# A change to a kernel

A Trainium2 kernel in raw Bass. Each change is traced through the code before it is run; then its result is given, and at the end why.

## The inputs

The reference program's inputs, by name, type and shape:

~~~text
L0_attn_hidden_states: float32 [8, 512, 128]
L0_attn_Wq: float32 [128, 128]
L0_attn_bq: float32 [128]
L0_attn_Wk: float32 [128, 128]
L0_attn_bk: float32 [128]
L0_attn_Wv: float32 [128, 128]
L0_attn_bv: float32 [128]
L0_attn_Wo: float32 [128, 128]
L0_attn_bo: float32 [128]
L0_attn_lambda_q1: float32 [16]
L0_attn_lambda_k1: float32 [16]
L0_attn_lambda_q2: float32 [16]
L0_attn_lambda_k2: float32 [16]
L0_attn_ln_w: float32 [128]
L0_attn_ln_b: float32 [128]
L0_ffn_W1: float32 [8, 128, 512]
L0_ffn_b1: float32 [8, 512]
L0_ffn_W2: float32 [8, 512, 128]
L0_ffn_b2: float32 [8, 128]
~~~

## The kernel

This version passes the check below. Parts that the changes do not touch are left out, as marked.

~~~python
import concourse.bass as bass
from concourse import mybir
from contextlib import ExitStack
F32 = mybir.dt.float32
BF16 = mybir.dt.bfloat16
I32 = mybir.dt.int32
ALU = mybir.AluOpType
ACT = mybir.ActivationFunctionType
AX = mybir.AxisListType
P = 128
B, S, D = 8, 512, 128
HEADS, HD = 8, 16
HALF = HEADS // 2
C = S // P
NT = B * C
EXP = 8
FF = 4 * D
FC = FF // P
FT = NT + (EXP * (P - 1)) // P
LAM_INIT = 0.8
OUT_SCALE = 1.0 - LAM_INIT
EPS = 1e-5
SCALE = 1.0 / HD ** 0.5
PARTS = 3
Q_PART = [0, 1, 2, 0, 1, 0]
K_PART = [0, 0, 0, 1, 1, 2]
MAX_ROW = len(Q_PART) * HD
KROWS = MAX_ROW + PARTS
VW = 32
STK = 3
PR = 8
T_B2, T_W1, T_B1 = 0, D, D + FF
TW = D + FF + FC
LAG = 24
LN_GROUPS = ((0, 1), (1, 4), (4, 8))
POOL_NORM = (6, 7)
STATS_AT = (-60, -59, -58, -57, -55, -54, -52, -50)
SHIFT_AT = (-58.5, -56.5, -49)
NORM_AT = (-58, -56, -55.8, -55.6, -48.5, -48.4, -48.6, -48.3)
FOLD_QK_AT = -61
QKV_AT = (-57.9, 4, 40, 72, 104, 136, 168, 200)
FIRST_PROJECT = (-49.6, -49.5)
FIRST_SPLIT = (-49.4, -49.3)
FIRST_STACK = (-49.2, -49.1, -48.9, -48.8)
ROUTE_AT = (-47, -46, -40.5)
TOKENS_AT = -45
ROWS_AT = (-44, -43, -43.9, -42.9)
POOL_ROWS = (2, 3)
INVERT_AT = -40
W2_AT = -48.35
B1_AT = -49.45
TABLE_AT = -40.2
FFN_FIRST = 6.0
FFN_PACE = 5.3
H1, D0, D1 = 1.01, 3.3, 3.85
TT = 1.5
EXP_OFF, PV_OFF = 0.2, 3.5
GATHER_PACE = 3.9
Z_SLACK = 4
FOLD_AT = 9
GATE_STEPS = 4
POOL_FINISH = (5, 6)
DVE_FINISH = tuple(b for b in range(B) if b not in POOL_FINISH)
FINISH_AT = (8.1, 8.2, 12.1, 12.2, 14.5, 8.1, 8.2, 18)
ROW_GROUPS = 4
RING = 3
WB = 3
XS = 3
def schedule():
    steps = []
    def at(time, *step):
        steps.append((time, len(steps), step))
    for b in range(B):
        at(STATS_AT[b], "stats", b)
        at(NORM_AT[b], "norm", b)
        at(NORM_AT[b] + 0.01, "store_xn", b)
        qkv = QKV_AT[b]
        at(qkv, "transpose_x", b)
# ... lines 79 to 111 left out
    for q in range(ROW_GROUPS):
        at(ROWS_AT[q], "rows", q)
    at(INVERT_AT, "invert")
    t = FFN_FIRST
    for f in range(FT):
        at(t - 6, "load_tile", f)
        at(t - TT, "turn_tile", f)
        at(t, "hidden", f, 0)
        at(t + H1, "hidden", f, 1)
        at(t + D0, "down_first", f)
        at(t + D1, "down", f)
        at(t + D1 + 0.5, "store_tile", f)
        t += FFN_PACE
    at(t + 1, "reload_x")
    for b in range(B):
        at(t + 2 + GATHER_PACE * b, "gather", b)
    last = 32 * B + LAG
    at(last + 4.5, "gate")
    for b in range(B):
        at(last + FINISH_AT[b], "finish", b)
    return [s for _, _, s in sorted(steps)]
def gated_attention_moe(nc, x, wq, bq, wk, bk, wv, bv, wo, bo, lq1, lk1, lq2, lk2,
                        ln_w, ln_b, w1, b1, w2, b2, out):
    steps = schedule()
    uses, fills = {}, {}
    for s in steps:
        if s == ("route", 1) or s[0] in ("invert", "transpose_x", "project", "values", "turn_max", "turn_o", "turn_z",
                                         "project_o", "bias_o", "b1", "turn_tile", "down_first", "hidden"):
            uses[s] = len(set(uses.values()))
        elif s[0] == "down":
            uses[s] = uses[("down_first", s[1])]
        if s in uses and s[0] != "down_first":
            fills[s] = len(fills) + 1
    x_v = x.rearrange("b (p c) d -> b p c d", c=C)
    out_v = out.rearrange("b (p c) d -> b p c d", c=C)
    xn_rows = nc.dram_tensor("xn_rows", (NT * P, D), F32, kind="Internal").ap()
    sorted_y = nc.dram_tensor("sorted_y", (FT * P, D), F32, kind="Internal").ap()
    ctx = ExitStack()
    with ctx:
        def sb(name, shape, dt=F32):
            return ctx.enter_context(nc.sbuf_tensor(name, shape, dt))
        def bank(name):
            return ctx.enter_context(nc.psum_tensor(name, [P, 512], F32))
        def sem(name):
            return ctx.enter_context(nc.semaphore(name))
        ident = sb("ident", [P, P])
        before = sb("before", [P, P])
        ones = sb("ones", [P, P])
        iota_bf = sb("iota_bf", [P, P], BF16)
        row_of = sb("row_of", [P, 1])
        iota = sb("iota", [P, 40])
        neg_half = sb("neg_half", [P, NT])
        wq_sb = sb("wq_sb", [P, D])
# ... lines 165 to 186 left out
        yg = xn
# ... lines 188 to 225 left out
        tiles_of = sb("tiles_of", [P, EXP])
        tile_end = sb("tile_end", [P, EXP])
        tile_base = sb("tile_base", [P, EXP])
        base = sb("base", [P, EXP])
        slot_f = sb("slot_f", [P, NT])
        slot = sb("slot", [P, NT], I32)
        texp_f = sb("texp_f", [P, FT])
        texp = sb("texp", [P, FT], I32)
        inverse = sb("inverse", [P, FT], I32)
        inverse_f = sb("inverse_f", [P, FT])
        xs = sb("xs", [P, XS, D])
        xsT = sb("xsT", [P, 2, P])
        pair = sb("pair", [P, WB, 2 * TW])
        x_again = table[:, 0:NT * D].rearrange("p (t d) -> p t d", d=D)
        hT = sb("hT", [P, 2, 2 * FC, P])
        work = hT[:, :, :, :].rearrange("p a k n -> p (a k n)")
        cmp = work[:, 0:512]
        onehot = work[:, 512:768].rearrange("p (e t) -> p e t", e=EXP)
        seen = work[:, 768:1024].rearrange("p (e t) -> p e t", e=EXP)
        zeros = work[:, 1024:1024 + EXP * NT]
        in_tile = work[:, 1280:1280 + NT * FT // 2].bitcast(BF16).rearrange("p (t f) -> p t f", f=FT)
        slot_row_i = work[:, 1904:1904 + NT].bitcast(I32)
        slot_tile_i = work[:, 1936:1936 + NT].bitcast(I32)
        slot_row = work[:, 1968:1968 + NT]
        slot_tile = work[:, 2000:2000 + NT]
        iota_i = work[:, 1280:1280 + P].bitcast(I32)
        row_of_i = work[:, 1408:1409].bitcast(I32)
        flat_pair = pair[:, :, :].rearrange("p a w -> p (a w)")
        at_row = flat_pair[:, 0:NT * P // 2].bitcast(BF16).rearrange("p (t r) -> p t r", r=P)
        token = (flat_pair[:, NT * P // 2:NT * P // 2 + NT * FT].bitcast(BF16)
                 .rearrange("p (t k f) -> p t k f", k=2, f=FT))
        y_sb = sb("y_sb", [P, 2, D])
        score_bank = [bank("score0"), bank("score1")]
        exp_bank = [bank("exp0"), bank("exp1")]
        pv_bank = bank("pv_bank")
        ring = [bank(f"ring{i}") for i in range(RING)]
        consts_ready = sem("consts_ready")
        iota_ready = sem("iota_ready")
        dve_consts = sem("dve_consts")
        small_loaded = sem("small_loaded")
        expert_loaded = sem("expert_loaded")
# ... lines 267 to 307 left out
        zT_ready = sem("zT_ready")
        s_ready = sem("s_ready")
        xn_stored = sem("xn_stored")
        slots_ready = sem("slots_ready")
        at_row_ready = sem("at_row_ready")
        pool_row_ready = sem("pool_row_ready")
        token_ready = sem("token_ready")
        slots_split = sem("slots_split")
        inverse_ready = sem("inverse_ready")
        count_ready = sem("count_ready")
        seen_ready = sem("seen_ready")
        texp_ready = sem("texp_ready")
        tile_loaded = [sem(f"tile_loaded{i}") for i in range(XS)]
        pair_loaded = [sem(f"pair_loaded{i}") for i in range(WB)]
        xsT_ready = sem("xsT_ready")
        hid_ready = [sem(f"hid_ready{j}") for j in range(2)]
        y_ready = sem("y_ready")
        y_stored = [sem(f"y_stored{i}") for i in range(2)]
        gathered = [sem(f"gathered{b}") for b in range(B)]
        gate_ready = sem("gate_ready")
        out_ready = sem("out_ready")
        pool_out_ready = sem("pool_out_ready")
        out_stored = sem("out_stored")
        dve_chain = sem("dve_chain")
        pool_chain = sem("pool_chain")
        act_chain = sem("act_chain")
        block = ctx.enter_context(nc.Block())
        def row(ap):
            return ap.rearrange("(a n) -> a n", a=1)
        SMALL = 6
        def finish(eng, ops, b, link):
            eng.wait_ge(gate_ready, b * GATE_STEPS // B + 1)
            eng.wait_ge(x_reloaded[b], 16)
            eng.wait_ge(s_ready, b + 1)
            tok = slice(C * b, C * b + C)
            link(ops.tensor_tensor(s_sb[:, tok, :], s_sb[:, tok, :], yg[:, tok, :], ALU.mult))
            return ops.tensor_tensor(s_sb[:, tok, :], s_sb[:, tok, :], x_again[:, tok, :], ALU.add)
        def find_rows(eng, ops, q):
            eng.wait_ge(slots_split, 1)
            for t in range(NT // ROW_GROUPS * q, NT // ROW_GROUPS * (q + 1)):
                last = ops.tensor_scalar(at_row[:, t, :], iota_bf[:, :], slot_row[:, t:t + 1], None, ALU.is_equal)
            return last
        @block.sync
        def _(sp):
            def load_x(b):
                sp.dma_start(xin[:, C * b:C * b + C, :], x_v[b]).then_inc(x_loaded[b], 16)
# ... lines 354 to 362 left out
            sp.dma_start(tab[:, 0:EXP, T_B2:T_B2 + D],
                         b2.unsqueeze(0).to_broadcast([P, EXP, D])).then_inc(expert_loaded, 16)
            sp.dma_start(tab[:, EXP, T_B2:T_B2 + D], b2[0:1].to_broadcast([P, D])).then_inc(expert_loaded, 16)
            sp.dma_start(wv_sb[:, :], wv).then_inc(small_loaded, 16)
            sp.dma_start(bv_sb[:, :], row(bv).to_broadcast([P, D])).then_inc(small_loaded, 16)
            sp.dma_start(wo_sb[:, :], wo).then_inc(small_loaded, 16)
            sp.dma_start(bo_sb[:, :], row(bo).to_broadcast([P, D])).then_inc(small_loaded, 16)
            sp.dma_start(lnw_sb[:, :], ln_w.rearrange("(p a) -> p a", a=1)).then_inc(small_loaded, 16)
            sp.dma_start(lnb_sb[:, :], ln_b.rearrange("(p a) -> p a", a=1)).then_inc(small_loaded, 16)
            def stack(queue, b, j):
                i, half = divmod(j, 2)
                dst, order = ((qs, Q_PART), (ks, K_PART))[i]
                for blk in range(3 * half, 3 * half + 3):
                    queue.dma_start(dst[blk * HD:(blk + 1) * HD, b % STK, :, :],
                                    parts[:, i, order[blk], :]).then_inc(stacked[b % STK], 16)
            for s in steps:
                kind = s[0]
                if kind == "stack":
                    b, j = s[1:]
                    sp.wait_ge(low_ready, 2 * b + j // 2 + 1)
                    if b >= STK:
                        sp.wait_ge(exp_done, 32 * (b - STK + 1))
                    stack(sp, b, j)
                elif kind == "store_xn":
                    b = s[1]
                    sp.wait_ge(xn_ready[b], 1)
                    sp.dma_start(xn_rows.rearrange("(p t) d -> p t d", t=NT)[:, C * b:C * b + C, :],
                                 xn[:, C * b:C * b + C, :]).then_inc(xn_stored, 16)
                elif kind == "ones":
                    sp.wait_ge(dve_consts, 1)
                    for slot_b in range(STK):
                        sp.dma_start(ks[MAX_ROW:KROWS, slot_b, :, :],
                                     ones_bf[:, :].unsqueeze(1).to_broadcast([PARTS, HEADS, S])).then_inc(ones_stacked, 16)
                elif kind == "load_w2":
                    for e in range(EXP):
                        sp.dma_start(w2_tab[:, e, :, :],
                                     w2[e].rearrange("(c p) n -> p c n", p=P)).then_inc(w2_loaded, 16)
                    sp.dma_start(w2_tab[:, EXP, :, :],
                                 w2[0].rearrange("(c p) n -> p c n", p=P)).then_inc(w2_loaded, 16)
                elif kind == "turn_max":
# ... lines 403 to 407 left out
                elif kind == "load_tile":
                    f = s[1]
                    if f == 0:
                        sp.wait_ge(texp_ready, 1)
                        sp.wait_ge(inverse_ready, 1)
                        sp.wait_ge(table_ready, 1)
                        sp.wait_ge(b1_ready, 1)
                    if f >= WB:
                        sp.wait_ge(y_ready, f - WB + 1)
                    e = sp.value_load(texp[0:1, f:f + 1], min_val=0, max_val=EXP - 1)
                    sp.dma_start(pair[:, f % WB, :], table[:, bass.ds(e * TW, 2 * TW)]).then_inc(pair_loaded[f % WB], 16)
                elif kind == "store_tile":
                    f = s[1]
                    sp.wait_ge(y_ready, f + 1)
                    sp.dma_start(sorted_y[f * P:(f + 1) * P, :], y_sb[:, f % 2, :]).then_inc(y_stored[f % 2], 16)
                elif kind == "reload_x":
                    for i in range(WB):
                        sp.wait_ge(pair_loaded[i], 16 * len(range(i, FT, WB)))
                    for b in range(B):
                        sp.dma_start(x_again[:, C * b:C * b + C, :], x_v[b]).then_inc(x_reloaded[b], 16)
                elif kind == "finish":
                    b = s[1]
                    if b in POOL_FINISH:
                        sp.wait_ge(pool_out_ready, POOL_FINISH.index(b) + 1)
# ... lines 432 to 436 left out
        def _(pool):
            chain = [0]
            def link(ins):
                chain[0] += 1
                ins.then_inc(pool_chain, 1)
                pool.wait_ge(pool_chain, chain[0])
            g = nc.gpsimd
            link(g.memset(ident[:, :], 0.0))
# ... lines 445 to 456 left out
            for s in steps:
                kind = s[0]
                if kind == "shift":
                    first, end = LN_GROUPS[s[1]]
                    tok = slice(C * first, C * end)
                    pool.wait_ge(stats_ready, end)
                    link(g.tensor_scalar(var_eps[:, tok], mv[:, tok, 1], EPS, None, ALU.add))
                    g.tensor_tensor(rstd[:, tok], var_eps[:, tok], neg_half[:, 0:C * (end - first)],
                                    ALU.pow).then_inc(rstd_ready, 1)
                elif kind == "norm" and s[1] in POOL_NORM:
                    b = s[1]
                    pool.wait_ge(shift_ready, 1 + [b >= end for _, end in LN_GROUPS].index(False))
                    for t in range(C * b, C * b + C):
                        last = g.tensor_scalar(xn[:, t, :], xin[:, t, :], rstd[:, t:t + 1], shift[:, t:t + 1],
                                               ALU.mult, ALU.add)
                    last.then_inc(xn_ready[b], 1)
                elif kind == "rows" and s[1] in POOL_ROWS:
                    find_rows(pool, g, s[1]).then_inc(pool_row_ready, 1)
                elif kind == "table":
                    pool.wait_ge(expert_loaded, 16 * 5)
                    tab = table[:, :].rearrange("p (e w) -> p e w", e=EXP + 1)
                    g.tensor_tensor(tab[:, 0:EXP, T_B2:T_B2 + D], tab[:, 0:EXP, T_B2:T_B2 + D],
                                    tab[:, 1:EXP + 1, T_B2:T_B2 + D], ALU.add).then_inc(table_ready, 1)
                elif kind == "load_tile":
                    f = s[1]
                    if f == 0:
                        pool.wait_ge(inverse_ready, 1)
                        pool.wait_ge(xn_stored, 16 * B)
                    if f >= XS:
                        pool.wait_ge(xsT_ready, f - XS + 1)
                    pool.indirect_dma_start(
                        xs[:, f % XS, :], None, xn_rows,
                        bass.IndirectOffsetOnAxis(ap=inverse[:, f:f + 1], axis=0)).then_inc(tile_loaded[f % XS], 16)
                elif kind == "split" and s[1] == 0:
                    i = s[2]
                    pool.wait_ge(mid_ready, i + 1)
                    g.tensor_tensor(parts[:, i, 2, :], rest[:, i, :], parts[:, i, 1, :],
                                    ALU.subtract).then_inc(low_ready, 1)
                elif kind == "split" and s[1] >= 2:
                    b, i = s[1:]
                    n = 2 * b + i
                    pool.wait_ge(rest_ready, n + 1)
                    if b >= 1:
                        pool.wait_ge(stacked[(b - 1) % STK], 12 * 16 * ((b - 1) // STK + 1))
                    g.tensor_copy(parts[:, i, 1, :], rest[:, i, :]).then_inc(mid_ready, 1)
                    pool.wait_ge(mid_ready, n + 1)
                    g.tensor_tensor(parts[:, i, 2, :], rest[:, i, :], parts[:, i, 1, :],
                                    ALU.subtract).then_inc(low_ready, 1)
                elif kind == "norm_o":
                    b = s[1]
                    pool.wait_ge(stats_o_ready, b + 1)
                    if b >= 1:
                        pool.wait_ge(z_ready, b)
                    link(g.tensor_scalar(var_eps_o[:, :], mv_o[:, :, 1], EPS, None, ALU.add))
                    link(g.tensor_tensor(rstd_o[:, :], var_eps_o[:, :], neg_half[:, 0:C], ALU.pow))
                    link(g.tensor_scalar(shift_o[:, :], mv_o[:, :, 0], -1.0, None, ALU.mult))
                    g.tensor_tensor(shift_o[:, :], shift_o[:, :], rstd_o[:, :], ALU.mult).then_inc(rstd_o_ready, 1)
                elif kind == "finish" and s[1] in POOL_FINISH:
                    finish(pool, g, s[1], link).then_inc(pool_out_ready, 1)
                elif kind == "gather":
                    if s[1] == 0:
                        for i in range(2):
                            pool.wait_ge(y_stored[i], 16 * len(range(i, FT, 2)))
                        pool.wait_ge(slots_ready, 1)
                    for t in range(C * s[1], C * s[1] + C):
                        pool.indirect_dma_start(
                            yg[:, t, :], None, sorted_y,
                            bass.IndirectOffsetOnAxis(ap=slot[:, t:t + 1], axis=0)).then_inc(gathered[t // C], 16)
        @block.scalar
        def _(act):
            a = nc.scalar
            act.dma_start(wq_sb[:, :], wq).then_inc(qk_loaded, 16)
            act.dma_start(wk_sb[:, :], wk).then_inc(qk_loaded, 16)
            for i, vec in enumerate((bq, bk)):
                act.dma_start(qk_bias[:, i:i + 1], vec.rearrange("(h d) -> d h", d=HD),
                              allow_slow_non_contiguous=True).then_inc(qk_loaded, 16)
            act.dma_start(lams[:, 0, :], row(lq1).to_broadcast([P, HD])).then_inc(lam_dots, 16)
            act.dma_start(lams[:, 1, :], row(lq2).to_broadcast([P, HD])).then_inc(lam_dots, 16)
            act.dma_start(lams[:, 2, :], row(lk1).to_broadcast([P, HD])).then_inc(lam_dots, 16)
            act.dma_start(lams[:, 3, :], row(lk2).to_broadcast([P, HD])).then_inc(lam_dots, 16)
            act.dma_start(b1_rows[:, :], b1.rearrange("e (c p) -> (e c) p", p=P)).then_inc(b1_loaded, 16)
            for s in steps:
                kind = s[0]
                shared = ring[uses[s] % RING] if s in uses else None
                if kind == "fold_qk":
                    act.wait_ge(qk_loaded, 16 * 4)
                    for i, w in enumerate((wq_sb, wk_sb)):
                        last = a.activation(wqk[:, i, :].rearrange("p (d h) -> p h d", d=HD),
                                            w[:, :].rearrange("p (h d) -> p h d", d=HD), ACT.Copy)
                    last.then_inc(qk_folded, 1)
                elif kind == "transpose_x" and s[1] == 0:
                    act.wait_ge(shared_filled, fills[s])
                    a.activation(xT[:, 0, :], shared[:, :], ACT.Copy).then_inc(xT_ready, 1)
                elif kind == "norm" and s[1] not in POOL_NORM:
                    b = s[1]
                    act.wait_ge(shift_ready, 1 + [b >= end for _, end in LN_GROUPS].index(False))
                    for t in range(C * b, C * b + C):
                        last = a.activation(xn[:, t, :], xin[:, t, :], ACT.Identity,
                                            bias=shift[:, t:t + 1], scale=rstd[:, t:t + 1])
                    last.then_inc(xn_ready[b], 1)
                elif kind == "fold":
                    act.wait_ge(lam_dots, 65)
                    a.activation(lam_exp[:, :], lam_dot[:, :], ACT.Exp).then_inc(lam_exps, 1)
                elif kind == "project":
                    b, i = s[1:]
                    act.wait_ge(shared_filled, fills[s])
                    if b == 0:
                        act.wait_ge(qk_loaded, 16 * 4)
                    if b >= 1:
                        act.wait_ge(stacked[(b - 1) % STK], 12 * 16 * ((b - 1) // STK + 1))
                    a.activation(parts[:, i, 0, :], shared[:, :], ACT.Identity,
                                 bias=qk_bias[:, i:i + 1]).then_inc(high_ready, 1)
                elif kind == "split" and s[1] < 2:
                    b, i = s[1:]
                    act.wait_ge(rest_ready, 2 * b + i + 1)
                    a.activation(parts[:, i, 1, :], rest[:, i, :], ACT.Copy).then_inc(mid_ready, 1)
                elif kind == "exp":
                    n = s[1]
                    act.wait_ge(exp_filled, n + 1)
                    if n >= PR:
                        act.wait_ge(pv_done, (n - PR) // 4 + 1)
                    a.activation(probs[:, n % PR, :], exp_bank[n % 2][:, :], ACT.Exp,
                                 scale=SCALE).then_inc(exp_done, 1)
                elif kind == "copy_o":
                    grp = s[1]
                    act.wait_ge(pv_done, 4 * grp + 4)
                    if grp >= 2:
                        act.wait_ge(shared_filled, fills[("turn_o", grp - 2)])
                    a.activation(oT[:, grp % 2, :], pv_bank[:, :], ACT.Copy).then_inc(o_copied, 1)
                elif kind == "turn_z":
                    act.wait_ge(shared_filled, fills[s])
                    if s[1] >= 1:
                        act.wait_ge(s_ready, s[1])
                    a.activation(zT[:, :], shared[:, :], ACT.Copy).then_inc(zT_ready, 1)
                elif kind == "hidden" and s[2] == 0:
                    f = s[1]
                    act.wait_ge(shared_filled, fills[s])
                    if f >= 2:
                        act.wait_ge(shared_filled, fills[("down", f - 2)])
                    for c in range(FC):
                        last = a.activation(hT[:, f % 2, c, :], shared[:, c * P:(c + 1) * P], ACT.Relu,
                                            bias=pair[:, f % WB, T_B1 + c:T_B1 + c + 1])
                    last.then_inc(hid_ready[0], 1)
                elif kind == "gate":
                    for b in range(B):
                        act.wait_ge(gathered[b], 16 * C)
                    for q in range(GATE_STEPS):
                        part = yg[:, NT // GATE_STEPS * q:NT // GATE_STEPS * (q + 1), :]
                        a.activation(part, part, ACT.Silu, scale=0.5).then_inc(gate_ready, 1)
        @block.vector
        def _(dve):
            v = nc.vector
            chain = [0]
            def link(ins):
                chain[0] += 1
                ins.then_inc(dve_chain, 1)
                dve.wait_ge(dve_chain, chain[0])
            v.memset(ones_bf[:, :], 1.0)
            v.memset(zeros, 0.0)
            link(v.memset(va[:, :, :, :, HD:VW], 0.0))
            v.memset(va[:, :, :, :, HD:HD + 1], 1.0).then_inc(dve_consts, 1)
            def fold():
                dve.wait_ge(lam_dots, 64)
                link(v.tensor_tensor(lam_prod[:, :, :], lams[:, 0:2, :], lams[:, 2:4, :], ALU.mult))
                v.tensor_reduce(lam_dot[:, :], lam_prod[:, :, :], AX.X, ALU.add).then_inc(lam_dots, 1)
                dve.wait_ge(lam_exps, 1)
                link(v.tensor_tensor(neg_lam[:, :], lam_exp[:, 1:2], lam_exp[:, 0:1], ALU.subtract))
                link(v.tensor_scalar(neg_lam[:, :], neg_lam[:, :], -LAM_INIT, None, ALU.add))
                dve.wait_ge(small_loaded, 16 * SMALL)
                w = HALF * HD
# ... lines 627 to 631 left out
                v.tensor_scalar(lnb_wide[:, :], ones[:, :], lnb_sb[:, 0:1], OUT_SCALE,
                                ALU.mult, ALU.mult).then_inc(folded, 1)
            def count_groups():
                dve.wait_ge(iota_ready, 1)
                two = cmp[:, 0:2 * NT].rearrange("p (t k) -> p t k", k=2)
                link(v.tensor_tensor(two, xin[:, :, 0:2], rstd[:, :].unsqueeze(2).to_broadcast([P, NT, 2]), ALU.mult))
                link(v.tensor_tensor(two, two, shift[:, :].unsqueeze(2).to_broadcast([P, NT, 2]), ALU.add))
                link(v.tensor_tensor(v01[:, :], two[:, :, 0], two[:, :, 1], ALU.add))
                link(v.scalar_tensor_tensor(v_abs[:, :], v01[:, :], -1.0, v01[:, :], ALU.mult, ALU.max))
                c3 = cmp[:, 0:NT * 15].rearrange("p (t k) -> p t k", k=15)
                link(v.tensor_tensor(c3, v_abs[:, :].unsqueeze(2).to_broadcast([P, NT, 15]),
                                     iota[:, 1:16].unsqueeze(1).to_broadcast([P, NT, 15]), ALU.is_ge))
                link(v.tensor_reduce(n_abs[:, :], c3, AX.X, ALU.add))
                link(v.tensor_scalar(sign[:, :], v01[:, :], 0.0, 2.0, ALU.is_ge, ALU.mult))
                link(v.scalar_tensor_tensor(h[:, :], sign[:, :], -1.0, n_abs[:, :], ALU.add, ALU.mult))
                v.tensor_scalar(wrap[:, 0, :], h[:, :], 0.0, 8.0, ALU.is_lt, ALU.mult)
                v.tensor_scalar(wrap[:, 1, :], h[:, :], -8.0, 8.0, ALU.is_lt, ALU.mult)
                link(v.tensor_scalar(wrap[:, 2, :], h[:, :], 8.0, -8.0, ALU.is_ge, ALU.mult))
                for i in range(3):
                    link(v.tensor_tensor(h[:, :], h[:, :], wrap[:, i, :], ALU.add))
                link(v.tensor_tensor(onehot[:, :, :], h[:, :].unsqueeze(1).to_broadcast([P, EXP, NT]),
                                     iota[:, 0:EXP].unsqueeze(2).to_broadcast([P, EXP, NT]), ALU.is_equal))
                v.tensor_reduce(count[:, :], onehot[:, :, :], AX.X, ALU.add).then_inc(count_ready, 1)
                flat = work[:, 768:1024]
                link(v.tensor_tensor_scan(flat, work[:, 512:768], zeros,
                                          0.0, ALU.add, ALU.add))
                v.tensor_tensor(seen[:, :, :], seen[:, :, :], onehot[:, :, :], ALU.subtract).then_inc(seen_ready, 1)
            def make_slots(fill, shared):
# ... lines 660 to 662 left out
                link(v.tensor_tensor(c2, tile_base[:, :].unsqueeze(2).to_broadcast([P, EXP, NT]),
                                     iota[:, 0:NT].unsqueeze(1).to_broadcast([P, EXP, NT]), ALU.is_gt))
                link(v.tensor_reduce(tiles_of[:, :], c2, AX.X, ALU.add))
                link(v.tensor_tensor_scan(tile_end[:, :], tiles_of[:, :], zeros[:, 0:EXP], 0.0, ALU.add, ALU.add))
                link(v.tensor_tensor(tile_base[:, :], tile_end[:, :], tiles_of[:, :], ALU.subtract))
                v.scalar_tensor_tensor(base[:, :], tile_base[:, :], float(P), shared[:, 0:EXP],
                                       ALU.mult, ALU.add).then_inc(counts_read, 1)
                dve.wait_ge(counts_read, 1)
                dve.wait_ge(seen_ready, 1)
                link(v.tensor_tensor(base[:, :], base[:, :], seen[:, :, 0], ALU.subtract))
                link(v.tensor_tensor(seen[:, :, :], seen[:, :, :],
                                     base[:, :].unsqueeze(2).to_broadcast([P, EXP, NT]), ALU.add))
                link(v.tensor_tensor(seen[:, :, :], seen[:, :, :], onehot[:, :, :], ALU.mult))
                link(v.tensor_reduce(slot_f[:, :], seen[:, :, :].rearrange("p e t -> p t e"), AX.X, ALU.add))
                v.tensor_copy(slot[:, :], slot_f[:, :]).then_inc(slots_ready, 1)
                dve.wait_ge(slots_ready, 1)
                v.tensor_scalar(slot_row_i, slot[:, :], P - 1, None, ALU.bitwise_and)
                link(v.tensor_scalar(slot_tile_i, slot[:, :], 7, None, ALU.logical_shift_right))
                v.tensor_copy(slot_row, slot_row_i)
                v.tensor_copy(slot_tile, slot_tile_i).then_inc(slots_split, 1)
            def find_tokens():
                dve.wait_ge(slots_split, 1)
                link(v.tensor_tensor(in_tile, slot_tile.unsqueeze(2).to_broadcast([P, NT, FT]),
                                     iota[:, 0:FT].unsqueeze(1).to_broadcast([P, NT, FT]), ALU.is_equal))
                v.tensor_tensor(token[:, :, 0, :], in_tile,
                                iota[:, 0:NT].unsqueeze(2).to_broadcast([P, NT, FT]), ALU.mult)
                v.tensor_scalar(token[:, :, 1, :], in_tile, row_of[:, 0:1], None, ALU.mult).then_inc(token_ready, 1)
            def tile_experts():
                c1 = cmp[:, 0:FT * (EXP - 1)].rearrange("p (f e) -> p f e", e=EXP - 1)
                link(v.tensor_tensor(c1, iota[:, 0:FT].unsqueeze(2).to_broadcast([P, FT, EXP - 1]),
                                     tile_base[:, 1:EXP].unsqueeze(1).to_broadcast([P, FT, EXP - 1]), ALU.is_ge))
                link(v.tensor_reduce(texp_f[:, :], c1, AX.X, ALU.add))
                v.tensor_copy(texp[:, :], texp_f[:, :]).then_inc(texp_ready, 1)
            for s in steps:
                kind = s[0]
                shared = ring[uses[s] % RING] if s in uses else None
                if kind == "stats":
                    b = s[1]
# ... lines 701 to 709 left out
                elif kind == "shift":
# ... lines 711 to 715 left out
                    v.scalar_tensor_tensor(shift[:, tok], mv[:, tok, 0], -1.0, rstd[:, tok],
                                           ALU.mult, ALU.mult).then_inc(shift_ready, 1)
                elif kind == "transpose_x" and s[1] >= 1:
                    b = s[1]
# ... lines 720 to 723 left out
                elif kind == "project":
# ... lines 725 to 728 left out
                    v.scalar_tensor_tensor(rest[:, i, :], shared[:, :], qk_bias[:, i:i + 1], parts[:, i, 0, :],
                                           ALU.add, ALU.subtract).then_inc(rest_ready, 1)
                elif kind == "split" and s[1] == 1:
                    b, i = s[1:]
# ... lines 733 to 735 left out
                elif kind == "values":
# ... lines 737 to 741 left out
                    v.tensor_tensor(va[:, b % 2, :, :, 0:HD],
                                    shared[:, 0:C * w].rearrange("p (c i d) -> p c i d", c=C, d=HD),
                                    bv_eff[:, :].rearrange("p (i d) -> p i d", d=HD).unsqueeze(1)
                                    .to_broadcast([P, C, HALF, HD]), ALU.add).then_inc(va_ready, 1)
                elif kind == "score":
                    n = s[1]
# ... lines 748 to 771 left out
                elif kind == "b1":
# ... lines 773 to 775 left out
                    v.tensor_copy(tab[:, 0:EXP, T_B1:T_B1 + FC], rows)
                    v.tensor_copy(tab[:, EXP, T_B1:T_B1 + FC], rows[:, 0, :]).then_inc(b1_ready, 1)
                elif kind == "turn_o":
                    grp = s[1]
# ... lines 780 to 787 left out
                    v.tensor_tensor(attn[:, b % 2, :, g2 * HALF * HD:(g2 + 1) * HALF * HD]
                                    .rearrange("p c (i d) -> p c i d", d=HD), o4[:, :, :, 0:HD],
                                    inv_sum[:, :].rearrange("p (c i) -> p c i", c=C).unsqueeze(3)
                                    .to_broadcast([P, C, HALF, HD]), ALU.mult).then_inc(attn_ready, 1)
                elif kind == "norm_o":
                    b = s[1]
# ... lines 794 to 802 left out
                elif kind == "scale_o":
# ... lines 804 to 807 left out
                    for c in range(C):
                        last = v.tensor_scalar(z[:, c, :], attn[:, b % 2, c, :], rstd_o[:, c:c + 1],
                                               shift_o[:, c:c + 1], ALU.mult, ALU.add)
                    last.then_inc(z_ready, 1)
                elif kind == "project_o":
# ... lines 813 to 817 left out
                    v.tensor_tensor(s_sb[:, C * b:C * b + C, :], shared[:, :].rearrange("p (c n) -> p c n", c=C),
                                    bo_eff[:, :].unsqueeze(1).to_broadcast([P, C, D]), ALU.add).then_inc(s_ready, 1)
                elif kind == "fold":
                    fold()
                elif kind == "bias_o":
                    dve.wait_ge(shared_filled, fills[s])
                    v.tensor_tensor(bo_eff[:, :], shared[:, 0:D], bo_sb[:, :], ALU.add).then_inc(bias_ready, 1)
                elif kind == "tokens":
                    find_tokens()
                elif kind == "rows" and s[1] not in POOL_ROWS:
                    find_rows(dve, v, s[1]).then_inc(at_row_ready, 1)
                elif kind == "invert":
                    dve.wait_ge(shared_filled, fills[s])
                    link(v.tensor_reduce(inverse_f[:, :], shared[:, 0:2 * FT].rearrange("p (k f) -> p f k", k=2),
                                         AX.X, ALU.add))
                    v.tensor_copy(inverse[:, :], inverse_f[:, :]).then_inc(inverse_ready, 1)
                elif kind == "route":
                    if s[1] == 0:
                        count_groups()
                    elif s[1] == 1:
                        make_slots(fills[s], shared)
                    else:
                        tile_experts()
                elif kind == "turn_tile":
                    f = s[1]
                    dve.wait_ge(shared_filled, fills[s])
# ... lines 844 to 846 left out
                elif kind == "hidden" and s[2] == 1:
# ... lines 848 to 850 left out
                        dve.wait_ge(shared_filled, fills[("down", f - 2)])
                    for c in range(FC):
                        last = v.tensor_scalar(hT[:, f % 2, FC + c, :], shared[:, c * P:(c + 1) * P],
                                               pair[:, f % WB, TW + T_B1 + c:TW + T_B1 + c + 1], 0.0,
                                               ALU.add, ALU.max)
                    last.then_inc(hid_ready[1], 1)
                elif kind == "down":
                    f = s[1]
                    dve.wait_ge(shared_filled, fills[s])
                    if f >= 2:
                        dve.wait_ge(y_stored[f % 2], 16 * (f // 2))
                    v.tensor_tensor(y_sb[:, f % 2, :], shared[:, 0:D], pair[:, f % WB, T_B2:T_B2 + D],
                                    ALU.add).then_inc(y_ready, 1)
                elif kind == "finish" and s[1] in DVE_FINISH:
                    finish(dve, v, s[1], link).then_inc(out_ready, 1)
        @block.tensor
        def _(pe):
            t = nc.tensor
            def free(use):
                if use >= RING:
                    pe.wait_ge(*reader[use - RING])
# ... lines 872 to 892 left out
            for s in steps:
# ... lines 894 to 1015 left out
                elif kind == "hidden":
                    f, j = s[1:]
                    if j == 0:
                        pe.wait_ge(pair_loaded[f % WB], 16 * (f // WB + 1))
                        pe.wait_ge(xsT_ready, f + 1)
                    free(uses[s])
# ... lines 1022 to 1042 left out
_INS = ["L0_attn_hidden_states", "L0_attn_Wq", "L0_attn_bq", "L0_attn_Wk", "L0_attn_bk", "L0_attn_Wv", "L0_attn_bv",
        "L0_attn_Wo", "L0_attn_bo", "L0_attn_lambda_q1", "L0_attn_lambda_k1", "L0_attn_lambda_q2",
        "L0_attn_lambda_k2", "L0_attn_ln_w", "L0_attn_ln_b", "L0_ffn_W1", "L0_ffn_b1", "L0_ffn_W2", "L0_ffn_b2"]
_OUTS = [((8, 512, 128), "float32")]
def kernel(**inputs):
# ... lines 1048 to 1053 left out
    for name in _INS:
        a = _np.ascontiguousarray(inputs[name])
        arrays[f"in_{name}_dram"] = a
        args.append(nc.dram_tensor(f"in_{name}_dram", a.shape, _mybir.dt.from_np(a.dtype), kind="ExternalInput").ap())
    for i, (shape, dtype) in enumerate(_OUTS):
        dt = _mybir.dt.from_np(_np.dtype(dtype))
        args.append(nc.dram_tensor(f"out_{i}_dram", shape, dt, kind="ExternalOutput").ap())
# ... lines 1061 to 1064 left out
~~~

## The check

Each version is built for the chip and then run in the instruction-level simulator with its race detector on. The run must end, and the outputs must be finite and agree with the reference within bounds. A version can fail by a data race, a semaphore race, a deadlock, NaN or inf, wrong values, a read of memory that it has not written, or a refusal by the build. The simulator fills memory that was never written with NaN and refuses most reads of bytes that still belong to an earlier tile. The race detector takes semaphore waits and drains, with what follows from them, as order. Queue order serves between TensorE's matmuls and transposes, except in the row-tile case below; on another engine it does not order a compute instruction's write after an earlier compute instruction's read, whatever the distance. It also counts as data races, when nothing orders them, two engines on one PSUM bank and 32-partition quadrant, reads included; two matmuls from different row tiles of one tiling mode into one bank and quadrant; and two Pool instructions in which different Q7 cores both read or both write the same 16 partitions, the cores being counted from each operand's start partition. A wait on an engine's compute instruction covers its earlier compute instructions. Most reads of SBUF or PSUM bytes last written under another tensor's name are refused, padding included.

## Change 1, to the kernel above

~~~diff
--- before.py
+++ after.py
@@ -51,11 +51,10 @@
 B1_AT = -49.45
 TABLE_AT = -40.2
 FFN_FIRST = 6.0
-FFN_PACE = 5.3
+FFN_PACE = 6.2
 H1, D0, D1 = 1.01, 3.3, 3.85
 TT = 1.5
 EXP_OFF, PV_OFF = 0.2, 3.5
-GATHER_PACE = 3.9
 Z_SLACK = 4
 FOLD_AT = 9
 GATE_STEPS = 4
@@ -66,6 +65,7 @@
 RING = 3
 WB = 3
 XS = 3
+YB = 2
 def schedule():
     steps = []
     def at(time, *step):
@@ -123,8 +123,7 @@
         at(t + D1 + 0.5, "store_tile", f)
         t += FFN_PACE
     at(t + 1, "reload_x")
-    for b in range(B):
-        at(t + 2 + GATHER_PACE * b, "gather", b)
+    at(t + 2, "load_y")
     last = 32 * B + LAG
     at(last + 4.5, "gate")
     for b in range(B):
@@ -144,8 +143,8 @@
             fills[s] = len(fills) + 1
     x_v = x.rearrange("b (p c) d -> b p c d", c=C)
     out_v = out.rearrange("b (p c) d -> b p c d", c=C)
-    xn_rows = nc.dram_tensor("xn_rows", (NT * P, D), F32, kind="Internal").ap()
-    sorted_y = nc.dram_tensor("sorted_y", (FT * P, D), F32, kind="Internal").ap()
+    xn_rows = nc.dram_tensor("xn_rows", (NT * P + 1, D), F32, kind="Internal").ap()
+    y_rows = nc.dram_tensor("y_rows", (NT * P + 1 + FT, D), F32, kind="Internal").ap()
     ctx = ExitStack()
     with ctx:
         def sb(name, shape, dt=F32):
@@ -232,14 +231,18 @@
         texp_f = sb("texp_f", [P, FT])
         texp = sb("texp", [P, FT], I32)
         inverse = sb("inverse", [P, FT], I32)
-        inverse_f = sb("inverse_f", [P, FT])
+        y_row = sb("y_row", [P, FT], I32)
         xs = sb("xs", [P, XS, D])
         xsT = sb("xsT", [P, 2, P])
         pair = sb("pair", [P, WB, 2 * TW])
+        by_token = [rows[1:NT * P + 1, :].rearrange("(p t) d -> p t d", t=NT) for rows in (xn_rows, y_rows)]
         x_again = table[:, 0:NT * D].rearrange("p (t d) -> p t d", d=D)
         hT = sb("hT", [P, 2, 2 * FC, P])
         work = hT[:, :, :, :].rearrange("p a k n -> p (a k n)")
         cmp = work[:, 0:512]
+        inverse_f = cmp[:, 0:FT]
+        spare = cmp[:, FT:2 * FT]
+        spare_f = cmp[:, 2 * FT:3 * FT]
         onehot = work[:, 512:768].rearrange("p (e t) -> p e t", e=EXP)
         seen = work[:, 768:1024].rearrange("p (e t) -> p e t", e=EXP)
         zeros = work[:, 1024:1024 + EXP * NT]
@@ -254,7 +257,7 @@
         at_row = flat_pair[:, 0:NT * P // 2].bitcast(BF16).rearrange("p (t r) -> p t r", r=P)
         token = (flat_pair[:, NT * P // 2:NT * P // 2 + NT * FT].bitcast(BF16)
                  .rearrange("p (t k f) -> p t k f", k=2, f=FT))
-        y_sb = sb("y_sb", [P, 2, D])
+        y_sb = sb("y_sb", [P, YB, D])
         score_bank = [bank("score0"), bank("score1")]
         exp_bank = [bank("exp0"), bank("exp1")]
         pv_bank = bank("pv_bank")
@@ -314,6 +317,7 @@
         token_ready = sem("token_ready")
         slots_split = sem("slots_split")
         inverse_ready = sem("inverse_ready")
+        y_row_ready = sem("y_row_ready")
         count_ready = sem("count_ready")
         seen_ready = sem("seen_ready")
         texp_ready = sem("texp_ready")
@@ -322,8 +326,8 @@
         xsT_ready = sem("xsT_ready")
         hid_ready = [sem(f"hid_ready{j}") for j in range(2)]
         y_ready = sem("y_ready")
-        y_stored = [sem(f"y_stored{i}") for i in range(2)]
-        gathered = [sem(f"gathered{b}") for b in range(B)]
+        y_stored = [sem(f"y_stored{i}") for i in range(YB)]
+        y_loaded = [sem(f"y_loaded{b}") for b in range(B)]
         gate_ready = sem("gate_ready")
         out_ready = sem("out_ready")
         pool_out_ready = sem("pool_out_ready")
@@ -386,10 +390,11 @@
                 elif kind == "store_xn":
                     b = s[1]
                     sp.wait_ge(xn_ready[b], 1)
-                    sp.dma_start(xn_rows.rearrange("(p t) d -> p t d", t=NT)[:, C * b:C * b + C, :],
+                    sp.dma_start(by_token[0][:, C * b:C * b + C, :],
                                  xn[:, C * b:C * b + C, :]).then_inc(xn_stored, 16)
                 elif kind == "ones":
                     sp.wait_ge(dve_consts, 1)
+                    sp.dma_start(xn_rows[0:1, :], zeros[0:1, 0:D]).then_inc(xn_stored, 16)
                     for slot_b in range(STK):
                         sp.dma_start(ks[MAX_ROW:KROWS, slot_b, :, :],
                                      ones_bf[:, :].unsqueeze(1).to_broadcast([PARTS, HEADS, S])).then_inc(ones_stacked, 16)
@@ -416,10 +421,11 @@
                         sp.wait_ge(y_ready, f - WB + 1)
                     e = sp.value_load(texp[0:1, f:f + 1], min_val=0, max_val=EXP - 1)
                     sp.dma_start(pair[:, f % WB, :], table[:, bass.ds(e * TW, 2 * TW)]).then_inc(pair_loaded[f % WB], 16)
-                elif kind == "store_tile":
-                    f = s[1]
-                    sp.wait_ge(y_ready, f + 1)
-                    sp.dma_start(sorted_y[f * P:(f + 1) * P, :], y_sb[:, f % 2, :]).then_inc(y_stored[f % 2], 16)
+                elif kind == "load_y":
+                    for i in range(YB):
+                        sp.wait_ge(y_stored[i], 16 * len(range(i, FT, YB)))
+                    for b in range(B):
+                        sp.dma_start(yg[:, C * b:C * b + C, :], by_token[1][:, C * b:C * b + C, :]).then_inc(y_loaded[b], 16)
                 elif kind == "reload_x":
                     for i in range(WB):
                         sp.wait_ge(pair_loaded[i], 16 * len(range(i, FT, WB)))
@@ -481,7 +487,7 @@
                     f = s[1]
                     if f == 0:
                         pool.wait_ge(inverse_ready, 1)
-                        pool.wait_ge(xn_stored, 16 * B)
+                        pool.wait_ge(xn_stored, 16 * (B + 1))
                     if f >= XS:
                         pool.wait_ge(xsT_ready, f - XS + 1)
                     pool.indirect_dma_start(
@@ -513,15 +519,14 @@
                     g.tensor_tensor(shift_o[:, :], shift_o[:, :], rstd_o[:, :], ALU.mult).then_inc(rstd_o_ready, 1)
                 elif kind == "finish" and s[1] in POOL_FINISH:
                     finish(pool, g, s[1], link).then_inc(pool_out_ready, 1)
-                elif kind == "gather":
-                    if s[1] == 0:
-                        for i in range(2):
-                            pool.wait_ge(y_stored[i], 16 * len(range(i, FT, 2)))
-                        pool.wait_ge(slots_ready, 1)
-                    for t in range(C * s[1], C * s[1] + C):
-                        pool.indirect_dma_start(
-                            yg[:, t, :], None, sorted_y,
-                            bass.IndirectOffsetOnAxis(ap=slot[:, t:t + 1], axis=0)).then_inc(gathered[t // C], 16)
+                elif kind == "store_tile":
+                    f = s[1]
+                    if f == 0:
+                        pool.wait_ge(y_row_ready, 1)
+                    pool.wait_ge(y_ready, f + 1)
+                    pool.indirect_dma_start(
+                        y_rows, bass.IndirectOffsetOnAxis(ap=y_row[:, f:f + 1], axis=0),
+                        y_sb[:, f % YB, :], None).then_inc(y_stored[f % YB], 16)
         @block.scalar
         def _(act):
             a = nc.scalar
@@ -599,7 +604,7 @@
                     last.then_inc(hid_ready[0], 1)
                 elif kind == "gate":
                     for b in range(B):
-                        act.wait_ge(gathered[b], 16 * C)
+                        act.wait_ge(y_loaded[b], 16)
                     for q in range(GATE_STEPS):
                         part = yg[:, NT // GATE_STEPS * q:NT // GATE_STEPS * (q + 1), :]
                         a.activation(part, part, ACT.Silu, scale=0.5).then_inc(gate_ready, 1)
@@ -685,7 +690,7 @@
                 link(v.tensor_tensor(in_tile, slot_tile.unsqueeze(2).to_broadcast([P, NT, FT]),
                                      iota[:, 0:FT].unsqueeze(1).to_broadcast([P, NT, FT]), ALU.is_equal))
                 v.tensor_tensor(token[:, :, 0, :], in_tile,
-                                iota[:, 0:NT].unsqueeze(2).to_broadcast([P, NT, FT]), ALU.mult)
+                                iota[:, 1:NT + 1].unsqueeze(2).to_broadcast([P, NT, FT]), ALU.mult)
                 v.tensor_scalar(token[:, :, 1, :], in_tile, row_of[:, 0:1], None, ALU.mult).then_inc(token_ready, 1)
             def tile_experts():
                 c1 = cmp[:, 0:FT * (EXP - 1)].rearrange("p (f e) -> p f e", e=EXP - 1)
@@ -831,6 +836,10 @@
                     link(v.tensor_reduce(inverse_f[:, :], shared[:, 0:2 * FT].rearrange("p (k f) -> p f k", k=2),
                                          AX.X, ALU.add))
                     v.tensor_copy(inverse[:, :], inverse_f[:, :]).then_inc(inverse_ready, 1)
+                    link(v.tensor_scalar(spare[:, :], inverse_f[:, :], 0.0, None, ALU.is_equal))
+                    link(v.scalar_tensor_tensor(spare_f[:, :], iota[:, 0:FT], float(NT * P + 1), spare[:, :],
+                                                ALU.add, ALU.mult))
+                    v.tensor_tensor(y_row[:, :], inverse_f[:, :], spare_f[:, :], ALU.add).then_inc(y_row_ready, 1)
                 elif kind == "route":
                     if s[1] == 0:
                         count_groups()
@@ -857,9 +866,9 @@
                 elif kind == "down":
                     f = s[1]
                     dve.wait_ge(shared_filled, fills[s])
-                    if f >= 2:
-                        dve.wait_ge(y_stored[f % 2], 16 * (f // 2))
-                    v.tensor_tensor(y_sb[:, f % 2, :], shared[:, 0:D], pair[:, f % WB, T_B2:T_B2 + D],
+                    if f >= YB:
+                        dve.wait_ge(y_stored[f % YB], 16 * (f // YB))
+                    v.tensor_tensor(y_sb[:, f % YB, :], shared[:, 0:D], pair[:, f % WB, T_B2:T_B2 + D],
                                     ALU.add).then_inc(y_ready, 1)
                 elif kind == "finish" and s[1] in DVE_FINISH:
                     finish(dve, v, s[1], link).then_inc(out_ready, 1)
~~~

### Trace

1. The diff, hunk by hunk.
- Constants: `FFN_PACE` 5.3 to 6.2, `GATHER_PACE` gone, `YB = 2` new.
- Schedule: eight `gather` steps become one `load_y` at t+2.
- DRAM: `xn_rows` has 4097 rows; `sorted_y` becomes `y_rows` with 4096+1+39 = 4136 rows.
- SBUF: `y_row` is added; `inverse_f`, `spare` and `spare_f` become views of `cmp` (hT); `by_token` views rows 1..4096; `y_sb` is sized by `YB`.
- Semaphores: `y_row_ready` and `y_loaded[b]` are added, `gathered` goes.
- SP: the `xn` store is shifted by a row, row 0 is stored from `zeros`, `store_tile` leaves, `load_y` enters.
- Pool: the `xn_stored` count becomes 16*9, the gather of y leaves, a scatter `store_tile` enters.
- ACT: `gate` waits on `y_loaded`.
- DVE: token numbers start at 1, `invert` also computes `y_row`, and `down` uses `YB`.

2. Token numbers. `token[:, t, 0, :]` is now `in_tile * (t+1)`, read from `iota[:, 1:33]`, inside the 40 columns. Both values are stored as BF16. The first is at most 32, exact. The second comes from `row_of`, whose fill is not printed; the old row formula "(p t)" with t=32 implies 32p, at most 4064 = 127*32, seven significant bits and exact. The sum runs 1..4096 for a real slot and is 0 for padding. `by_token[0]` places token (p, t) at row 1+32p+t. First token: row 1. Last: 1+4064+31 = 4096. These agree with the gather index.

3. Row 0 of `xn_rows`. Padding slots now gather row 0. Who writes it? `sp.dma_start(xn_rows[0:1, :], zeros[0:1, 0:D])` in step "ones", after `sp.wait_ge(dve_consts, 1)`. DVE issues `v.memset(zeros, 0.0)` before the memset that increments `dve_consts`, and a wait covers earlier instructions of that engine. `zeros` is work 1024:1280; `iota_i` and `in_tile` start at 1280, `seen` ends at 1024, so nothing printed overwrites it before FFN. Nine DMAs increment `xn_stored`: eight batches and this one, 144 in all. Pool waits for `16 * (B + 1)` = 144, the full total, so partial completions cannot meet it early.

4. When is `zeros` next overwritten? hT slot 1 is work 1024:2048, first written by `hidden` with f=1. That follows Pool's wait for 144, then the tile gather, the PE turn, `xsT_ready`, and the hidden matmuls. The DMA's read of `zeros` is ordered before it.

5. `inverse_f` in `cmp`. FT = 32 + 1016//128 = 39, so the three views use columns 0:39, 39:78 and 78:117. The previous printed user, `tile_experts` at -40.5, has c1 in columns 0:273, read by a linked `tensor_reduce`; DVE waits for that read before `invert` at -40 writes. All views belong to hT, so the name does not change. The risk is on the other side: ACT writes hT[:, 0, 0, :], work 0:128, in `hidden`(0,0). Can that pass the unlinked read in `v.tensor_tensor(y_row...)`? ACT waits for `shared_filled`, whose PE matmul waited for `xsT_ready` >= 1, incremented by DVE's `turn_tile` 0 at 4.5, later than `invert` in DVE's program. The wait covers the `y_row` instruction and the `inverse` copy.

6. New DVE arithmetic. `inverse_f` is linked before its readers; `spare` and `spare_f` are linked. `spare_f` = (f + 4097) * spare. For a real slot `y_row` = 1..4096. For padding it is f+4097: f=0 gives 4097, f=19 gives 4116, f=38 gives 4135, the last of 4136 rows. All are below 2^24, which the Trainium skill's VectorE page gives as the bound of exactness. All operands are SBUF, start at partition 0 and are aligned; the int32 output is a conversion, as in `tensor_copy(inverse)`. Nothing is out of bounds.

7. The scatter. Pool waits for `y_row_ready` at f=0, so the offsets are final; `pool.wait_ge(y_ready, f + 1)` covers `y_sb[:, f % 2, :]`. Reuse of the slot: DVE `down` 2 waits for `y_stored[0]` >= 16, met only by scatter 0; f=3 waits for `y_stored[1]` >= 16; f=20 waits for `y_stored[0]` >= 160, ten scatters; f=38 waits for 304, nineteen. The next scatter on a semaphore is issued only after the `y_ready` that follows this wait, so two scatters of one semaphore are never in flight together.

8. Do scatters f and f+1 overlap in DRAM? They are not ordered: `down` f+1 waits only for scatter f-1. Real slots hold distinct tokens, so their rows differ. Padding rows differ by f: 4097+f. The actual bytes are disjoint. A detector that took the whole `y_rows` as each scatter's destination would object; judged by bytes touched there is no conflict. This stays a residual doubt.

9. Duplicates inside one scatter. A tile with several padding slots names row 4097+f repeatedly. The Trainium skill's DMA page says repeated scatter indices leave one writer's data, and advises unique indices. Here `load_y` reads rows 1..4096 only, so the dump row's content is never used. The padding inputs are zeros, so y is finite too.

10. `load_y`. SP waits for `y_stored[0]` >= 16*20 = 320 and `y_stored[1]` >= 16*19 = 304, the totals for 39 scatters. Every one of 4096 tokens has one slot, so all rows read were written; row 0 and the dump rows are not read. `yg = xn`: earlier readers of xn are the store DMAs and the PE. Pool waited for `xn_stored` 144 before its first gather, ahead of every scatter. PE's last `transpose_x` is at 200, before `down` 38 at 241.6+3.85 in the same program; `down` 38's matmul feeds `y_ready` 39 and the last scatter. Both readers are covered.

11. The gate. `y_loaded[b]` gets one 16 each; ACT waits for all eight before the first in-place Silu. Step q=0 touches tokens 0:8 and q=3 touches 24:32. `finish` waits for `gate_ready` as before.

12. Program order and deadlock. t after the loop is 6+39*6.2 = 247.8: `reload_x` 248.8, `load_y` 249.8, gate 284.5. Pool order is load 0 (0), load 1 (6.2), store 0 (10.35), load 2 (12.4), store 1 (16.55). Load 3 at 18.6 needs `xsT_ready` 1, already due at 4.5. Store f needs `down` f at 0.5 earlier; `down` f needs store f-2. A middle trip: `down` 20 at 133.85 needs store 18 at 121.95. Every new wait points to an earlier step. SP's `load_tile` f>=3 keeps its own `y_ready` wait, so moving `store_tile` away drops no needed wait for `pair`.

13. Pace and the ring. `down_first` and `down` share a use, 0.55 apart. Three newer ring uses between them would make PE wait for a reader that is not yet fed. No FFN step falls there: `hidden`(f,1) is at t+1.01 and the next `turn_tile` at t+4.7. The attention steps' times are partly in left-out lines of `schedule`, so this cannot be closed by number; three in so short a window looks unlikely.

14. Space: `y_row` takes 39*4 = 156 bytes, and the removed `inverse_f` took 156. `y_sb` is unchanged.

15. Weighing. No certain fault was found. The riskiest new access is the set of unordered scatters into `y_rows`, closed by `spare_f` giving `f + 4097` and by distinct tokens elsewhere. ACT's overwrite of `cmp` is closed by the `xsT_ready` wait. A pass is forecast, with a data race from conservative scatter footprints as the main alternative and a ring stall from the new pace behind it.

Verdict before the run: it passes the check (chance of passing: 80 in 100).

### Result

The version passed the check. It also gave the right result on a Trainium2 chip.

## Why change 1 passed

A near version failed with a data race:

~~~text
RaceCondition: Single-core race (core 0)
WRITE(y_rows) without proper synchronization with prior op WRITE(y_rows) that updates y_stored0 to 208, but this WRITE only waited on y_stored0 >= 192. Both are SDMA packets (numbered per (queue, engine) ring, over the whole run, in the order their producers registered them): prior is packets on SWDGE queue 0 (qPoolDynamic) engines 0,1,2,3,4,5,6,7,8,9,10,11,12,13,14,15 (#50 on engine 0); current is packets on SWDGE queue 0 (qPoolDynamic) engines 6,7,8,9,10,11,12,13,14,15 (#52 on engine 0): the two DMAs spray these bytes over their engines differently (or the simulator does not know which engin [cut]
[cut]
~~~

From that version to this one:

~~~diff
--- before.py
+++ after.py
@@ -145,5 +145,5 @@
     out_v = out.rearrange("b (p c) d -> b p c d", c=C)
     xn_rows = nc.dram_tensor("xn_rows", (NT * P + 1, D), F32, kind="Internal").ap()
-    y_rows = nc.dram_tensor("y_rows", (NT * P + 1, D), F32, kind="Internal").ap()
+    y_rows = nc.dram_tensor("y_rows", (NT * P + 1 + FT, D), F32, kind="Internal").ap()
     ctx = ExitStack()
     with ctx:
@@ -232,5 +232,5 @@
         texp = sb("texp", [P, FT], I32)
         inverse = sb("inverse", [P, FT], I32)
-        inverse_f = sb("inverse_f", [P, FT])
+        y_row = sb("y_row", [P, FT], I32)
         xs = sb("xs", [P, XS, D])
         xsT = sb("xsT", [P, 2, P])
@@ -241,4 +241,7 @@
         work = hT[:, :, :, :].rearrange("p a k n -> p (a k n)")
         cmp = work[:, 0:512]
+        inverse_f = cmp[:, 0:FT]
+        spare = cmp[:, FT:2 * FT]
+        spare_f = cmp[:, 2 * FT:3 * FT]
         onehot = work[:, 512:768].rearrange("p (e t) -> p e t", e=EXP)
         seen = work[:, 768:1024].rearrange("p (e t) -> p e t", e=EXP)
@@ -315,4 +318,5 @@
         slots_split = sem("slots_split")
         inverse_ready = sem("inverse_ready")
+        y_row_ready = sem("y_row_ready")
         count_ready = sem("count_ready")
         seen_ready = sem("seen_ready")
@@ -518,7 +522,9 @@
                 elif kind == "store_tile":
                     f = s[1]
+                    if f == 0:
+                        pool.wait_ge(y_row_ready, 1)
                     pool.wait_ge(y_ready, f + 1)
                     pool.indirect_dma_start(
-                        y_rows, bass.IndirectOffsetOnAxis(ap=inverse[:, f:f + 1], axis=0),
+                        y_rows, bass.IndirectOffsetOnAxis(ap=y_row[:, f:f + 1], axis=0),
                         y_sb[:, f % YB, :], None).then_inc(y_stored[f % YB], 16)
         @block.scalar
@@ -831,4 +837,8 @@
                                          AX.X, ALU.add))
                     v.tensor_copy(inverse[:, :], inverse_f[:, :]).then_inc(inverse_ready, 1)
+                    link(v.tensor_scalar(spare[:, :], inverse_f[:, :], 0.0, None, ALU.is_equal))
+                    link(v.scalar_tensor_tensor(spare_f[:, :], iota[:, 0:FT], float(NT * P + 1), spare[:, :],
+                                                ALU.add, ALU.mult))
+                    v.tensor_tensor(y_row[:, :], inverse_f[:, :], spare_f[:, :], ALU.add).then_inc(y_row_ready, 1)
                 elif kind == "route":
                     if s[1] == 0:
~~~

The easiest place to break is the unordered pair of neighbouring scatters. `down` f+1 waits only for scatter f-1, so scatters f and f+1 can write `y_rows` at the same time. Real tokens have distinct rows, while padding slots have `inverse` 0.

The near version used `inverse[:, f:f + 1]` as offset, so padding in every tile went to row 0. Its message reports a write taking `y_stored0` to 208 and a later one that waited only for 192. 208 is thirteen scatters, so the prior is f=24. The later one is likely f=25, whose predecessor `down` 24 waits for 16 * 12 = 192. The message names no row, but real tokens have distinct rows, so the only row that two scatters can share is row 0. It adds that the two DMAs spray these bytes over engines differently, or that the simulator does not know how, so queue order gives nothing. The DMA page agrees that two DMAs are not ordered without a completion wait.

This version scatters by `y_row`. `float(NT * P + 1)` plus `iota[:, 0:FT]`, times `spare`, gives padding of tile f row 4097+f, up to 4135 in 4136 rows. The padding of tiles 24 and 25 goes to rows 4121 and 4122. Repeats inside one scatter remain, but `load_y` reads rows 1 to 4096 only. `y_row_ready` orders the offsets before the first scatter.

The trace in hindsight. The forecast was right. Step 8 decided it: distinct tokens for real slots and 4097+f for padding. The pass settles step 8's doubt: the checker judged the scatters by the rows they touch and not by the whole tensor. It also settles step 13's doubt about the ring at the new pace, and step 9's repeats inside one scatter were not reported. Step 2 rested on the left-out fill of `row_of`. Steps 5 and 10 rested on left-out lines for the increment of `xsT_ready` and the PE's reads of `xn`, and step 13 on left-out schedule times.

To carry over. When a gather is turned into scatters with several in flight, check the rows that padding slots name across neighbouring scatters, because a shared dump row is a write-write race even if nobody reads it. Compare the reuse distance of the buffer's semaphore with the pairs that can overlap.
